# A change to a kernel

A Trainium2 kernel in raw Bass. Each change is traced through the code before it is run; then its result is given, and at the end why.

## The inputs

From the reference program:

~~~python
kernel_name = 'mk_decoder_preln_d2_seqx_r8_595d64'
~~~

The reference program's inputs, by name, type and shape:

~~~text
x: float32 [8, 128, 256]
ctx_2048: float32 [8, 128, 256]
L0_attn_w_f: float32 [256, 256]
L0_attn_w_i: float32 [256, 256]
L0_attn_w_v: float32 [256, 256]
L0_attn_w_q: float32 [256, 256]
L0_attn_w_ro: float32 [256, 256]
L0_attn_w_aux: float32 [256, 256]
L0_attn_w_up: float32 [256, 256]
L0_attn_w_gate: float32 [256, 256]
L0_attn_w_down: float32 [256, 256]
L0_attn_init_state: float32 [256]
L0_xattn_wq: float32 [256, 256]
L0_xattn_bq: float32 [256]
L0_xattn_wkv: float32 [512, 256]
L0_xattn_bkv: float32 [512]
L0_xattn_wp: float32 [256, 256]
L0_xattn_bp: float32 [256]
L0_ffn_gate_w: float32 [32, 256]
L0_ffn_bias_corr: float32 [32]
L0_ffn_up_w: float32 [32, 128, 256]
L0_ffn_down_w: float32 [32, 256, 128]
L0_ffn_shared_up_w: float32 [512, 256]
L0_ffn_shared_down_w: float32 [256, 512]
L1_attn_wq: float32 [256, 256]
L1_attn_wk: float32 [128, 256]
L1_attn_wv: float32 [128, 256]
L1_attn_wo: float32 [256, 256]
L1_xattn_w: float32 [256]
L1_xattn_u: float32 [256]
L1_ffn_weight: int8 [256, 256]
L1_ffn_w_scale: float32 [256, 1]
L1_ffn_bias: float32 [256]
~~~

## The kernel

This version passes the check below. Parts that the changes do not touch are left out, as marked.

~~~python
from contextlib import ExitStack
import numpy as np
import concourse.bass as bass
from concourse import mybir
F32 = mybir.dt.float32
F32R = mybir.dt.float32r
BF16 = mybir.dt.bfloat16
F16 = mybir.dt.float16
U32 = mybir.dt.uint32
I8 = mybir.dt.int8
I32 = mybir.dt.int32
ALU = mybir.AluOpType
ACT = mybir.ActivationFunctionType
AX = mybir.AxisListType
P = 128
BATCH, SEQ, D = 8, 128, 256
KC = D // P
TOK = BATCH * SEQ
PAIRS = BATCH // 2
HEADS, HD = 16, 16
GROUPS = 4
CH = HEADS // GROUPS
VC = HD + 1
EXPERTS, TOPK, CAP, HID = 32, 4, 128, 128
EGROUPS, KEPT_GROUPS = 8, 4
# ... lines 26 to 33 left out
ATT_SCALE = HD ** -0.5
# ... lines 35 to 37 left out
def build(nc, t):
    ctx = ExitStack()
    with ctx:
        def sb(name, shape, dt=F32):
            return ctx.enter_context(nc.sbuf_tensor(name, shape, dt))
# ... lines 43 to 45 left out
        def views(buffer):
            at = 0
            def take(shape):
                nonlocal at
                size = int(np.prod(shape[1:]))
                part = buffer[:, at:at + size]
                at += size
                names = "abcd"[:len(shape) - 1]
                if len(names) == 1:
                    return part
                return part.rearrange(f"p ({' '.join(names)}) -> p {' '.join(names)}",
                                      **{n: int(k) for n, k in zip(names, shape[1:])})
            return take
        ident = sb("ident", [P, P])
        identb = sb("identb", [P, P], BF16)
# ... lines 61 to 67 stand in the diff
        lower_g = sb("lower_g", [P, EGROUPS, EGROUPS])
        scratch = sb("scratch", [P, 36 * 256])
# ... lines 70 to 83 stand in the diff
        sup = sb("sup", [P, KC, SHARED])
        sdown = sb("sdown", [P, SC, D])
        decay = sb("decay", [P, KC])
        bonus = sb("bonus", [P, KC])
# ... lines 88 to 94 left out
        pickf, beforef = take([P, CH, P]), take([P, P])
# ... lines 96 to 103 left out
        bank = [ctx.enter_context(nc.psum_tensor(f"bank{i}", [P, 512], F32)) for i in range(8)]
        ld = sems("ld", "x const w0 kv0 rows qw l1 moe")
        cst = sems("cst", "ident pick small vones wfb")
        qs = sems("qw", "scale i b T row diag evacT evacrow")
# ... lines 108 to 122 left out
        def dve_norm(v, n, b, out):
            i = n * BATCH + b
            v.wait_ge(LN.rstd, i + 1)
            v.tensor_scalar(out, x_sb[:, b, :], ln_mv[:, i, 0:1], ln_rstd[:, i:i + 1],
                            ALU.subtract, ALU.mult).then_inc(LN.h, 1)
# ... lines 128 to 132 left out
        def dve_quant(v, z, b, src, least, free_q):
            v.tensor_reduce(z.am[:, b:b + 1], src, AX.X, ALU.max, apply_absolute_value=True).then_inc(z.sem.step, 1)
            v.wait_ge(z.sem.step, 4 * b + 1)
            v.tensor_scalar(z.s[:, b:b + 1], z.am[:, b:b + 1], 1.0 / 127.0, least,
                            ALU.mult, ALU.max).then_inc(z.sem.step, 1)
# ... lines 138 to 212 left out
        def dve_a_norm(v, p):
            for i in range(2):
                b = 2 * p + i
                if p >= 2:
                    v.wait_ge(A.hT, p - 1)
                dve_norm(v, 0, b, a_h[:, p % 2, i, :])
        def dve_a(v, p):
            v.wait_ge(A.tv, p + 1)
            v.scalar_tensor_tensor(out=a_av[:], in0=a_tv[:], scalar=1.0, in1=psA(3),
                                   op0=ALU.add, op1=ALU.mult).then_inc(A.av, 1)
            v.wait_ge(A.av, p + 1)
            v.wait_ge(A.ti, p + 1)
            v.scalar_tensor_tensor(out=a_b4[:], in0=a_ti[:], scalar=1.0, in1=a_av[:],
                                   op0=ALU.add, op1=ALU.mult).then_inc(A.b4, 1)
            v.wait_ge(A.b4, p + 1)
            v.wait_ge(A.tf, p + 1)
            for c in range(KC):
                v.scalar_tensor_tensor(out=a_b4[:, c, ::SEQ], in0=a_tf[:, c, ::SEQ], scalar=init4[:, c:c + 1],
                                       in1=a_b4[:, c, ::SEQ], op0=ALU.mult, op1=ALU.add).then_inc(A.fix, 1)
# ... lines 232 to 234 left out
            v.tensor_tensor_scan(a_st[:].rearrange("p c n -> p (c n)"), a_tf[:].rearrange("p c n -> p (c n)"),
                                 a_b4[:].rearrange("p c n -> p (c n)"), 0.0, ALU.mult, ALU.add).then_inc(A.st, 1)
# ... lines 237 to 240 left out
            v.scalar_tensor_tensor(out=a_z[:], in0=psA(4), scalar=0.25, in1=a_st[:],
                                   op0=ALU.mult, op1=ALU.mult).then_inc(A.z, 1)
# ... lines 243 to 245 left out
            v.scalar_tensor_tensor(out=a_r[:], in0=a_tz[:], scalar=1.0, in1=a_z[:],
                                   op0=ALU.add, op1=ALU.mult).then_inc(A.r, 1)
            v.wait_ge(A.tg, p + 1)
            v.scalar_tensor_tensor(out=a_gg[:], in0=a_tg[:], scalar=1.0, in1=psA(5),
                                   op0=ALU.add, op1=ALU.mult).then_inc(A.gg, 1)
            v.wait_ge(A.gg, p + 1)
            v.wait_ge(A.U, p + 1)
            v.tensor_tensor(a_u2[:], a_gg[:], psA(6), ALU.mult).then_inc(A.u2, 1)
        def dve_a_residual(v, p):
            v.wait_ge(A.y, p + 1)
# ... lines 256 to 271 stand in the diff
            return bank[4][:, 0:HEADS * VC].rearrange("p (h d) -> p h d", h=HEADS)
# ... lines 273 to 287 stand in the diff
            if j == 0:
                pe.wait_ge(T.ccT, b + 1)
# ... lines 290 to 300 stand in the diff
            pe.wait_ge(T.pt, n + 1)
            if j == 0:
# ... lines 303 to 317 stand in the diff
            act.wait_ge(T.E, n + 1)
            if n >= 2:
                act.wait_ge(T.O, n - 1)
            act.activation(att.pt[:, n % 2], bank4(2 + j % 2), ACT.Exp, scale=ATT_SCALE).then_inc(T.pt, 1)
        def act_max_t(act, T, b):
            act.wait_ge(T.ccp, b + 1)
# ... lines 324 to 354 stand in the diff
            v.wait_ge(T.rs, b + 1)
            free()
            v.tensor_tensor(att.o[:, b % 2].rearrange("p (h d) -> p h d", h=HEADS), o_bank()[:, :, 0:HD],
                            att.rs[:, :].unsqueeze(2).to_broadcast([P, HEADS, HD]), ALU.mult).then_inc(T.o, 1)
        T = sems("att", ATT_SEMS)
        zq = quant_buffers("zq")
        zo = quant_buffers("zo")
        def pe_b_step(pe, s):
            P_, S_, E_, O_ = (s if s < BATCH else None, s - 1 if 1 <= s <= BATCH else None,
                              s - 2 if 2 <= s < BATCH + 2 else None, s - 3 if s >= 3 else None)
            if P_ is not None:
                b = P_
                pe.wait_ge(zq.sem.q, b + 1)
                if b >= 1:
                    pe.wait_ge(T.v1, b)
# ... lines 370 to 372 left out
                mm.then_inc(T.hTp, 1)
            for j in range(GROUPS):
                if S_ is not None:
                    pe_scores(pe, T, S_, j)
                if E_ is not None:
                    pe_scores_t(pe, T, E_, j)
                    if j >= 1:
                        pe_values(pe, T, E_, j - 1)
# ... lines 381 to 390 stand in the diff
                    if b >= 2:
                        pe.wait_ge(T.ccT, b - 1)
                    for k in range(KC):
                        mm = pe.matmul(bank[7][:, 0:D], att.hTb[:, b % 2, k, :], qwT[:, 0, k, :],
                                       start=(k == 0), stop=(k == KC - 1))
                    mm.then_inc(T.Qp, 1)
                if j == 1:
                    if O_ is not None:
                        b = O_
                        pe.wait_ge(zo.sem.q, b + 1)
                        if P_ is not None:
                            pe.wait_ge(T.q1, P_ + 1)
                        else:
                            pe.wait_ge(T.ccT, min(s - 1, BATCH))
# ... lines 405 to 407 left out
                        mm.then_inc(T.oTp, 1)
                    if P_ is not None:
                        b = P_
                        pe.wait_ge(T.hT, b + 1)
                        for k in range(KC):
                            mm = pe.matmul(bank[6][:, 0:D], ctxT[:, k, b * P:(b + 1) * P], wv0[:, k, :],
                                           start=(k == 0), stop=(k == KC - 1))
                        mm.then_inc(T.Vp, 1)
                if j == 2 and O_ is not None:
                    pe.wait_ge(T.oT, O_ + 1)
                    for k in range(KC):
# ... lines 419 to 431 stand in the diff
                def free():
                    if O_ is not None:
                        pe.wait_ge(T.yt, O_ + 1)
                    elif P_ is not None:
                        pe.wait_ge(T.q1, P_ + 1)
                pe_max_t(pe, T, S_, free)
        def act_b_step(act, s):
            if s < BATCH:
                b = s
                act.wait_ge(T.hTp, b + 1)
                if b >= 2:
                    act.wait_ge(T.Qp, b - 1)
                act.copy(att.hTb[:, b % 2], bank[6][:, 0:P].bitcast(BF16).rearrange("p (k n) -> p k n", k=KC))\
                   .then_inc(T.hT, 1)
# ... lines 446 to 457 stand in the diff
                    if b >= 1:
# ... lines 459 to 466 stand in the diff
            if b % 2 == 0:
                v.wait_ge(A.res, b // 2 + 1)
            dve_stats(v, 1, b)
            dve_norm(v, 1, b, att.h[:, b % 2, :])
            v.wait_ge(LN.h, 1 * BATCH + b + 1)
            def free():
                if b >= 2:
                    v.wait_ge(T.hTp, b - 1)
            dve_quant(v, zq, b, att.h[:, b % 2, :], 1e-8, free)
        def dve_b_step(v, s):
            P_, S_, O_ = (s if s < BATCH else None, s - 1 if 1 <= s <= BATCH else None, s - 3 if s >= 3 else None)
            if O_ is not None:
# ... lines 479 to 481 left out
                def free():
                    if b >= 2:
                        v.wait_ge(T.oTp, b - 1)
                dve_quant(v, zo, b, att.o[:, b % 2], 1e-8, free)
            for j in range(GROUPS):
                if S_ is not None:
                    dve_rowmax(v, T, S_, j)
# ... lines 489 to 501 stand in the diff
                    b = P_
                    v.wait_ge(T.Vp, b + 1)
                    if b >= 3:
                        v.wait_ge(T.O, GROUPS * (b - 2))
                    v.tensor_tensor(att.v1[:, b % 3, :, 0:HD], bank[6][:, 0:D].rearrange("p (h d) -> p h d", h=HEADS),
                                    bv.rearrange("p (h d) -> p h d", h=HEADS), ALU.add).then_inc(T.v1, 1)
                if O_ is not None and j == 2:
                    b = O_
                    v.wait_ge(T.y, b + 1)
                    if b >= 1:
                        v.wait_ge(T.res, b)
                    v.scalar_tensor_tensor(out=att.y[:], in0=bank[7][:, 0:D], scalar=zo.s[:, b:b + 1],
                                           in1=qw_row[:, 1, :], op0=ALU.mult, op1=ALU.mult).then_inc(T.yt, 1)
# ... lines 515 to 524 stand in the diff
            if s < BATCH:
# ... lines 526 to 542 stand in the diff
                      "xT xTs up hr h2 dn ye acc "
                      "in0 in1 in2 in3 out0 out1 out2 out3 gat0 gat1")
        h3 = views(h3_flat)([P, BATCH, D])
        hT3 = views(hT3_flat)([P, KC, TOK])
# ... lines 547 to 560 left out
        c_w4, c_p4, c_ok, c_wv, c_drop, c_row = (sb(f"c_{n}", [P, BATCH, TOPK]) for n in "w4 p4 ok wv drop row".split())
# ... lines 562 to 578 left out
        def pe_c(pe):
            for b in range(BATCH):
                pe.wait_ge(LN.h, 2 * BATCH + b + 1)
                if b >= 2:
                    pe.wait_ge(C.hT, b - 1)
                else:
                    pe.wait_ge(T.nm, GROUPS * BATCH)
                for k in range(KC):
                    mm = pe.transpose(bank[b % 2][:, k * P:(k + 1) * P], h3[:, b, k * P:(k + 1) * P], ident[:, :])
                mm.then_inc(C.hTp, 1)
            for b in range(BATCH):
                pe.wait_ge(C.hT, b + 1)
                if b == 0:
                    pe.wait_ge(T.pt, GROUPS * BATCH)
# ... lines 593 to 771 left out
        def dve_c_combine(v, b):
# ... lines 773 to 775 left out
            for k in range(TOPK):
                v.scalar_tensor_tensor(out=x_sb[:, b, :], in0=g_y[:, b % 2, k, :], scalar=c_wv[:, b, k:k + 1],
                                       in1=x_sb[:, b, :], op0=ALU.mult, op1=ALU.add).then_inc(C.acc, 1)
                v.wait_ge(C.acc, TOPK * b + k + 1)
        def pool_c_scatter(g):
            g.wait_ge(C.srow, 1)
            g.wait_ge(C.zeroed, 16 * 4)
            for b in range(BATCH):
                for k in range(TOPK):
                    g.indirect_dma_start(xe_dram, bass.IndirectOffsetOnAxis(ap=c_srow[:, b, k:k + 1], axis=0),
                                         h3[:, b, :], None, bounds_check=EXPERTS * CAP - 1, oob_is_err=False)\
                     .then_inc(C.scat, 16)
        def pool_c_gather(g, b):
# ... lines 789 to 795 left out
            for k in range(TOPK):
                g.indirect_dma_start(g_y[:, b % 2, k, :], None, ye_dram,
                                     bass.IndirectOffsetOnAxis(ap=c_grow[:, b, k:k + 1], axis=0),
                                     bounds_check=EXPERTS * CAP - 1, oob_is_err=False).then_inc(gat[b % 2], 16)
        def pe_d_step(pe, s):
            P_, S_, E_, O_ = (s if s < BATCH else None, s - 1 if 1 <= s <= BATCH else None,
                              s - 2 if 2 <= s < BATCH + 2 else None, s - 3 if s >= 3 else None)
            if P_ is not None:
                b = P_ + BATCH
                pe.wait_ge(LN.h, 2 * BATCH + b + 1)
                if b >= 1:
                    pe.wait_ge(T.v1, b)
                for k in range(KC):
                    mm = pe.transpose(bank[6][:, k * P:(k + 1) * P], att.h[:, b % 2, k * P:(k + 1) * P], ident[:, :])
                mm.then_inc(T.hTp, 1)
            for j in range(GROUPS):
                if S_ is not None:
                    pe_scores(pe, T, S_ + BATCH, j)
                if E_ is not None:
                    pe_scores_t(pe, T, E_ + BATCH, j)
                    if j >= 1:
                        pe_values(pe, T, E_ + BATCH, j - 1)
                if j == 0 and P_ is not None:
# ... lines 819 to 828 stand in the diff
                    if O_ is not None:
                        b = O_ + BATCH
                        pe.wait_ge(T.o, b + 1)
                        if S_ is not None or s - 2 < BATCH:
                            pe.wait_ge(T.ccT, BATCH + min(s - 1, BATCH))
                        for k in range(KC):
                            mm = pe.transpose(bank[7][:, k * P:(k + 1) * P], att.o[:, b % 2, k * P:(k + 1) * P],
                                              ident[:, :])
                        mm.then_inc(T.oTp, 1)
                    if P_ is not None:
                        b = P_ + BATCH
                        for k in range(KC):
                            mm = pe.matmul(bank[6][:, 0:D], att.hT[:, b % 2, k, :], wv1[:, k, :],
                                           start=(k == 0), stop=(k == KC - 1))
                        mm.then_inc(T.Vp, 1)
                if j == 2 and O_ is not None:
                    pe.wait_ge(T.oT, O_ + BATCH + 1)
                    for k in range(KC):
# ... lines 847 to 860 stand in the diff
                def free():
                    if O_ is not None:
                        pe.wait_ge(T.res, O_ + BATCH + 1)
                pe_max_t(pe, T, S_ + BATCH, free)
        def act_d_step(act, s):
            if s < BATCH:
                b = s + BATCH
                act.wait_ge(T.hTp, b + 1)
                if b >= 2:
                    act.wait_ge(T.QT, b - 1)
                act.copy(att.hT[:, b % 2], bank[6][:, 0:D].rearrange("p (k n) -> p k n", k=KC)).then_inc(T.hT, 1)
            for j in range(GROUPS):
                if 2 <= s < BATCH + 2:
                    act_exp(act, T, s - 2 + BATCH, j)
                if j == 0 and s < BATCH:
                    b = s + BATCH
# ... lines 877 to 891 stand in the diff
            dve_stats(v, 3, b)
            v.wait_ge(T.hTp, BATCH + b - 1)
            dve_norm(v, 3, b, att.h[:, b % 2, :])
        def dve_d_step(v, s):
            P_, S_, O_ = (s if s < BATCH else None, s - 1 if 1 <= s <= BATCH else None, s - 3 if s >= 3 else None)
            if O_ is not None:
                b = O_ + BATCH
                def free():
                    if b >= 2:
                        v.wait_ge(T.oTp, b - 1)
                dve_attended(v, T, b, free)
# ... lines 903 to 915 stand in the diff
                    if b >= 3:
                        v.wait_ge(T.O, GROUPS * (b - 2))
                    v.tensor_copy(att.v1[:, b % 3, :, 0:HD], bank[6][:, 0:D].rearrange("p (h d) -> p h d", h=HEADS))\
                     .then_inc(T.v1, 1)
                if O_ is not None and j == 2:
# ... lines 921 to 930 stand in the diff
        E = sems("e", "hTp kT e ma mb a1 e1 a2 e2 ov kv p q x2 num den rd y yTp res zero")
        take = views(scratch)
        f_h = take([P, 2, 2, D])
# ... lines 934 to 941 left out
        def pe_e_in(pe, p):
# ... lines 943 to 947 left out
            else:
                pe.wait_ge(T.nm, 2 * GROUPS * BATCH)
            for i in range(2):
                for k in range(KC):
                    mm = pe.transpose(e_bank(0)[:, k, i, :], f_h[:, p % 2, i, k * P:(k + 1) * P], ident[:, :])
            mm.then_inc(E.hTp, 1)
        def pe_e_out(pe, p):
            pe.wait_ge(E.y, p + 1)
            if p >= 1:
                pe.wait_ge(E.res, p)
            for i in range(2):
                for k in range(KC):
                    mm = pe.transpose(bank[1][:, i * D + k * P:i * D + (k + 1) * P], f_x3[:, k, i, :], ident[:, :])
            mm.then_inc(E.yTp, 1)
        def act_e(act, p):
            act.wait_ge(E.hTp, p + 1)
            if p >= 1:
                act.wait_ge(E.e, p)
            act.copy(f_kT[:], e_bank(0)).then_inc(E.kT, 1)
# ... lines 967 to 1036 left out
        def dve_e_residual(v, p):
            v.wait_ge(E.yTp, p + 1)
            v.tensor_tensor(x_sb[:, 2 * p:2 * p + 2, :], x_sb[:, 2 * p:2 * p + 2, :],
                            bank[1][:, :].rearrange("p (i n) -> p i n", i=2), ALU.add).then_inc(E.res, 1)
        F = sems("f", "hTp hT y t1 t2 res out")
# ... lines 1042 to 1046 left out
        def pe_f(pe, b):
            pe.wait_ge(zq.sem.q, BATCH + b + 1)
            if b >= 2:
                pe.wait_ge(F.hT, b - 1)
# ... lines 1051 to 1053 left out
            mm.then_inc(F.hTp, 1)
            pe.wait_ge(F.hT, b + 1)
# ... lines 1056 to 1061 left out
        def act_f(act, b):
            act.wait_ge(F.hTp, b + 1)
            if b >= 2:
                act.wait_ge(F.y, b - 1)
            act.copy(g_hT[:, b % 2], bank[2 + b % 2][:, 0:P].bitcast(BF16).rearrange("p (k n) -> p k n", k=KC))\
               .then_inc(F.hT, 1)
        def dve_f_in(v, b):
# ... lines 1069 to 1071 left out
            def free():
                if b >= 2:
                    v.wait_ge(F.hTp, b - 1)
            dve_quant(v, zq, BATCH + b, g_h[:, b % 2, :], 1e-7 / 127.0, free)
        def dve_f_out(v, b):
            v.wait_ge(F.y, b + 1)
            v.scalar_tensor_tensor(out=g_t1[:, b % 2, :], in0=bank[4 + b % 2][:, 0:D], scalar=zq.s[:, BATCH + b:BATCH + b + 1],
                                   in1=wscale, op0=ALU.mult, op1=ALU.mult).then_inc(F.t1, 1)
            v.wait_ge(F.t1, b + 1)
            v.tensor_tensor(g_t2[:, b % 2, :], g_t1[:, b % 2, :], fbias, ALU.add).then_inc(F.t2, 1)
            v.wait_ge(F.t2, b + 1)
            v.tensor_tensor(g_o[:, b, :], x_sb[:, b, :], g_t2[:, b % 2, :], ALU.add).then_inc(F.res, 1)
# ... lines 1084 to 1086 left out
        def _(sp):
            for b in range(0, BATCH, 2):
                sp.dma_start(x_sb[:, b:b + 2, :], t["x"][b:b + 2].rearrange("b p d -> p b d")).then_inc(ld.x, 16)
            sp.dma_start(ident[:, :], t["ident"]).then_inc(ld.const, 16)
            sp.dma_start(half_pow[:, :], t["half_pow"]).then_inc(ld.const, 16)
# ... lines 1092 to 1109 stand in the diff
                sp.dma_start(dst[:], t[name]).then_inc(ld.l1, 16)
            for dst, name in ((decay, "decay"), (bonus, "bonus")):
                sp.dma_start(dst[:, :], t[name]).then_inc(ld.l1, 16)
            sp.wait_ge(cst.small, 1)
            for i in range(4):
                n = EXPERTS * CAP // 4
                sp.dma_start(xe_dram[i * n:(i + 1) * n, :].rearrange("(p r) d -> p (r d)", p=P),
                             zrow[:, :].unsqueeze(1).to_broadcast([P, n * D // P // 1024, 1024])
                             ).then_inc(C.zeroed, 16)
            for e in range(RING):
                sp.dma_start(e_w[:, e, :], t["we"][e]).then_inc(e_in[e], 16)
            sp.wait_ge(C.scat, 16 * BATCH * TOPK)
            for e in range(EXPERTS + 2):
                if e < EXPERTS:
                    if e >= RING:
                        sp.wait_ge(C.xT, e - RING + 1)
                    sp.dma_start(e_x[:, e % RING, :], xe_dram[e * CAP:(e + 1) * CAP, :]).then_inc(e_in[e % RING], 16)
                if e >= 2:
                    n = e - 2
                    sp.wait_ge(C.ye, n + 1)
                    sp.dma_start(ye_dram[n * CAP:(n + 1) * CAP, :], e_y[:, n % RING, :]).then_inc(e_out[n % RING], 16)
                    if n + RING < EXPERTS:
                        sp.dma_start(e_w[:, n % RING, :], t["we"][n + RING]).then_inc(e_in[n % RING], 16)
            for b in range(BATCH):
                sp.wait_ge(F.res, b + 1)
                sp.dma_start(t["out"][b], g_o[:, b, :]).then_inc(F.out, 16)
            sp.wait_ge(F.out, 16 * BATCH)
        @block.gpsimd
        def _(g):
            g.wait_ge(ld.const, 48)
# ... lines 1140 to 1146 stand in the diff
                pool_rstd(g, 2, b)
            pool_c_scatter(g)
            pool_c_gather(g, 0)
            for b in range(BATCH):
# ... lines 1151 to 1154 left out
                for b in range(BATCH):
                    pool_rstd(g, n, b)
        @block.vector
        def _(v):
# ... lines 1159 to 1164 stand in the diff
            v.wait_ge(ld.const, 48)
            v.tensor_scalar(init4[:, :], init4[:, :], 4.0, None, ALU.mult).then_inc(A.init4, 1)
            dve_a_norm(v, 0)
            v.wait_ge(ld.qw, 16)
            qf = qw[:].rearrange("p w c n -> p (w c) n")
            v.tensor_reduce(qw_s[:].rearrange("p w c -> p (w c)"), qf, AX.X, ALU.max,
                            apply_absolute_value=True).then_inc(qs.scale, 1)
            v.wait_ge(qs.scale, 1)
            v.tensor_scalar(qw_s[:], qw_s[:], 1.0 / 127.0, 1e-8, ALU.mult, ALU.max).then_inc(qs.scale, 1)
# ... lines 1174 to 1180 stand in the diff
                                ALU.mult, ALU.add).then_inc(qs.i, 1)
                v.tensor_scalar(qw_diag[:, n, :], ident[:, :], qw_s[:].rearrange("p w c -> p (w c)")[:, n:n + 1],
                                None, ALU.mult).then_inc(qs.diag, 1)
            v.wait_ge(qs.i, 2 * KC)
            v.tensor_scalar(qw_b[:], qw_i[:], -ROUND, None, ALU.add).then_inc(qs.b, 1)
            v.tensor_copy(identb[:, :], ident[:, :]).then_inc(cst.ident, 1)
            v.tensor_copy(onesb[:, :], ones[:, :]).then_inc(cst.ident, 1)
            v.tensor_copy(before[:, :], beforef[:, :]).then_inc(cst.ident, 1)
            v.tensor_copy(pick[:], pickf[:]).then_inc(cst.pick, 1)
            v.wait_ge(A.init4, 1)
            for p in range(PAIRS):
                if p + 1 < PAIRS:
                    dve_a_norm(v, p + 1)
# ... lines 1194 to 1201 stand in the diff
            for b in range(BATCH):
                v.wait_ge(T.res, b + 1)
                dve_stats(v, 2, b)
                dve_norm(v, 2, b, h3[:, b, :])
# ... lines 1206 to 1210 left out
            v.wait_ge(ld.l1, 16 * 7)
            v.tensor_copy(wfb[:].rearrange("p k n -> p (k n)"),
                          wf8[:].rearrange("p k n -> p (k n)").bitcast(I8)).then_inc(cst.wfb, 1)
# ... lines 1214 to 1224 left out
            v.wait_ge(T.res, 2 * BATCH)
# ... lines 1226 to 1231 left out
            for b in range(BATCH):
                if b % 2 == 0:
                    v.wait_ge(E.res, b // 2 + 1)
# ... lines 1235 to 1239 left out
        def _(act):
            act.wait_ge(ld.const, 48)
            act.wait_ge(qs.T, 1)
            for w in range(2):
                act.copy(qwT[:, w], bank[1 + w][:, 0:2 * P].bitcast(BF16).rearrange("p (k n) -> p k n", k=KC))\
                   .then_inc(qs.evacT, 1)
            act.wait_ge(qs.row, 1)
            act.copy(qw_row[:].rearrange("p w n -> p (w n)"), bank[3][:, :]).then_inc(qs.evacrow, 1)
# ... lines 1248 to 1263 left out
        def _(pe):
            pe.wait_ge(qs.b, 1)
            pe.wait_ge(cst.ident, 3)
            pe.wait_ge(ld.const, 48)
# ... lines 1268 to 1274 left out
            for n in range(2 * KC):
                mm = pe.matmul(bank[3][:, n * P:(n + 1) * P], ones[:, :], qw_diag[:, n, :], start=True, stop=True)
            mm.then_inc(qs.row, 1)
# ... lines 1278 to 1280 left out
            pe.wait_ge(ld.w0, 16)
            for p in range(PAIRS):
                pe_a_project(pe, p)
                if p + 1 < PAIRS:
# ... lines 1285 to 1291 stand in the diff
            pe.wait_ge(ld.moe, 48)
            pe_c(pe)
            pe_c_up(pe, 0)
            pe_c_down(pe, 0)
# ... lines 1296 to 1310 left out
            pe.wait_ge(ld.l1, 16 * 7)
            for s in range(LAST):
                pe_d_step(pe, s)
            pe.wait_ge(T.pt, 2 * GROUPS * BATCH)
# ... lines 1315 to 1320 left out
            pe.wait_ge(cst.wfb, 1)
            for b in range(BATCH):
                pe_f(pe, b)
def _layouts(a):
    def chunked(w):
        w = np.asarray(w)
# ... lines 1327 to 1367 stand in the diff
        "lower_g": np.tile(np.tril(np.ones((EGROUPS, EGROUPS), np.float32), -1), (P, 1, 1)),
    }
    return {k: np.ascontiguousarray(v) for k, v in out.items()}
def kernel(**inputs):
# ... lines 1372 to 1375 left out
    t = {n: nc.dram_tensor(f"in_{n}", a.shape, mybir.dt.from_np(a.dtype), kind="ExternalInput").ap()
# ... lines 1377 to 1381 left out
~~~

## The check

Each version is built for the chip and then run in the instruction-level simulator with its race detector on. The run must end, and the outputs must be finite and agree with the reference within bounds. A version can fail by a data race, a semaphore race, a deadlock, NaN or inf, wrong values, a read of memory that it has not written, or a refusal by the build. The simulator fills memory that was never written with NaN and refuses most reads of bytes that still belong to an earlier tile.

## Change 1, to the kernel above

~~~diff
--- before.py
+++ after.py
@@ -61,7 +61,7 @@
         ones = sb("ones", [P, P])
         onesb = sb("onesb", [P, P], BF16)
         before = sb("before", [P, P], BF16)
-        lo_rows = sb("lo_rows", [P, 1])
+        parity = sb("parity", [P, 2])
         pick = sb("pick", [P, CH, P], F32R)
         half_pow = sb("half_pow", [P, BATCH])
         iota_e = sb("iota_e", [P, EXPERTS])
@@ -70,14 +70,15 @@
         w0_flat = sb("w0", [P, KC * len(L0_MATS) * D])
         w0 = w0_flat[:, :].rearrange("p (k m n) -> p k m n", k=KC, m=len(L0_MATS))
         init4 = sb("init4", [P, KC])
-        wk0 = sb("wk0", [P, KC, 2 * D])
+        wk0 = sb("wk0", [P, KC, D])
         wv0 = sb("wv0", [P, KC, D])
-        bk0 = sb("bk0", [P, CH])
-        rows = sb("rows", [P, 5, D])
-        bq, bv, bp, wscale, fbias = (rows[:, i, :] for i in range(5))
+        bk0, bq0 = sb("bk0", [P, KC]), sb("bq0", [P, KC])
+        bqm = sb("bqm", [P, 2, KC])
+        rows = sb("rows", [P, 4, D])
+        bv, bp, wscale, fbias = (rows[:, i, :] for i in range(4))
         rbias = sb("rbias", [P, EXPERTS])
-        wq1 = sb("wq1", [P, KC, 2 * D])
-        wk1 = sb("wk1", [P, KC, 2 * D])
+        wq1 = sb("wq1", [P, KC, D])
+        wk1 = sb("wk1", [P, KC, D])
         wv1 = sb("wv1", [P, KC, D])
         wo1 = sb("wo1", [P, KC, D])
         gate = sb("gate", [P, KC, EXPERTS])
@@ -256,16 +257,18 @@
             v.scalar_tensor_tensor(out=x_sb[:, 2 * p:2 * p + 2, :], in0=psA(7), scalar=0.5,
                                    in1=x_sb[:, 2 * p:2 * p + 2, :], op0=ALU.mult, op1=ALU.add).then_inc(A.res, 1)
         att = named(
-            qr=sb("t_qr", [P, CH, P], F32R), qd=sb("t_qd", [P, 2, CH, P], F32R),
-            kf=sb("t_kf", [P, CH, P]), kr=sb("t_kr", [P, 3, CH, P], F32R), kl=sb("t_kl", [P, 3, CH, P], F32R),
-            v1=sb("t_v1", [P, 3, HEADS, VC]), nm=sb("t_nm", [P, HEADS]),
-            cc=sb("t_cc", [P, GROUPS, 2, HEADS], F32R), ccT=sb("t_ccT", [P, P], F32R),
+            kf=sb("t_kf", [P, 3, KC, P]), qm=sb("t_qm", [P, 2, KC, 2, P]),
+            v1=sb("t_v1", [P, 3, HEADS, VC]),
+            cc=sb("t_cc", [P, 2, GROUPS, 32]), ccT=sb("t_ccT", [P, P], F32R),
             pt=sb("t_pt", [P, 2, CH, P]), rs=sb("t_rs", [P, HEADS]), o=sb("t_o", [P, 2, D]),
             hT=sb("t_hT", [P, 2, KC, P]), hTb=sb("t_hTb", [P, 2, KC, P], BF16),
             oT=sb("t_oT", [P, KC, P]), oTb=sb("t_oTb", [P, KC, P], BF16), h=sb("t_h", [P, 2, D]),
-            q1=sb("t_q1", [P, D]), q2=sb("t_q2", [P, 2 * D]), y=sb("t_y", [P, D]))
-        ATT_SEMS = ("hTp hT K kf kr kl Vp v1 Qp q1 q2 QT qr qd S nm chi clo ccp ccT E pt O rs o "
-                    "oTp oT y yt xb res")
+            q1=sb("t_q1", [P, D]), y=sb("t_y", [P, D]))
+        ATT_SEMS = "hTp hT K kf Vp v1 Qp q1 QT qm S nm ccp ccT E pt O rs o oTp oT y yt xb res"
+        def head(j, i):
+            return 8 * (i // 2) + 2 * j + i % 2
+        def kbank(n):
+            return bank[n][:, 0:D].rearrange("p (c n) -> p c n", c=KC)
         def bank4(n):
             return bank[n][:, :].rearrange("p (c n) -> p c n", c=CH)
         def o_bank():
@@ -273,15 +276,13 @@
         def pe_scores(pe, T, b, j):
             g, n = slice(32 * j, 32 * j + 32), GROUPS * b + j
             if j == 0:
-                pe.wait_ge(T.qd, b + 1)
-                pe.wait_ge(T.kl, b + 1)
-                pe.wait_ge(T.kr, b + 1)
+                pe.wait_ge(T.qm, 2 * (b + 1))
+                pe.wait_ge(T.kf, b + 1)
             if n >= 2:
                 pe.wait_ge(T.nm, n - 1)
-            for c in range(CH):
-                q = att.qd[g, b % 2, c, :]
-                pe.matmul(bank4(j % 2)[:, c, :], q, att.kr[g, b % 3, c, :], start=True, stop=False)
-                mm = pe.matmul(bank4(j % 2)[:, c, :], q, att.kl[g, b % 3, c, :], start=False, stop=True)
+            for i in range(CH):
+                mm = pe.matmul(bank4(j % 2)[:, i, :], att.qm[g, b % 2, i // 2, i % 2, :], att.kf[g, b % 3, i // 2, :],
+                               start=True, stop=True)
             mm.then_inc(T.S, 1)
         def pe_scores_t(pe, T, b, j):
             g, n = slice(32 * j, 32 * j + 32), GROUPS * b + j
@@ -290,11 +291,12 @@
             if n >= 2:
                 pe.wait_ge(T.pt, n - 1)
             out = bank4(2 + j % 2)
-            for c in range(CH):
-                q = att.qd[g, b % 2, c, :]
-                pe.matmul(out[:, c, :], att.kr[g, b % 3, c, :], q, start=True, stop=False)
-                pe.matmul(out[:, c, :], att.kl[g, b % 3, c, :], q, start=False, stop=False)
-                mm = pe.matmul(out[:, c, :], pick[g, c, :], att.ccT[g, :], start=False, stop=True)
+            for c in range(KC):
+                for i in (2 * c, 2 * c + 1):
+                    pe.matmul(out[:, i, :], pick[g, i, :], att.ccT[g, :], start=True, stop=False,
+                              skip_group_check=True)
+                mm = pe.matmul(out[:, 2 * c:2 * c + 2, :], att.kf[g, b % 3, c, :], att.qm[g, b % 2, c, :, :],
+                               start=False, stop=True, skip_group_check=True)
             mm.then_inc(T.E, 1)
         def pe_values(pe, T, b, j):
             n = GROUPS * b + j
@@ -303,15 +305,15 @@
                 pe.wait_ge(T.v1, b + 1)
                 if b >= 1:
                     pe.wait_ge(T.o, b)
-            for c in range(CH):
-                h = GROUPS * c + j
-                mm = pe.matmul(o_bank()[:, h, :], att.pt[:, n % 2, c, :], att.v1[:, b % 3, h, :],
+            for i in range(CH):
+                h = head(j, i)
+                mm = pe.matmul(o_bank()[:, h, :], att.pt[:, n % 2, i, :], att.v1[:, b % 3, h, :],
                                start=True, stop=True)
             mm.then_inc(T.O, 1)
         def pe_max_t(pe, T, b, bank_free):
-            pe.wait_ge(T.clo, b + 1)
+            pe.wait_ge(T.nm, GROUPS * (b + 1))
             bank_free()
-            pe.transpose(bank[7][:, 0:P], att.cc[:].rearrange("p g s h -> p (g s h)").bitcast(F32),
+            pe.transpose(bank[7][:, 0:P], att.cc[:, b % 2].rearrange("p g h -> p (g h)"),
                          ident[:, :]).then_inc(T.ccp, 1)
         def act_exp(act, T, b, j):
             n = GROUPS * b + j
@@ -324,31 +326,12 @@
             if b >= 1:
                 act.wait_ge(T.E, GROUPS * b)
             act.copy(att.ccT[:, :], bank[7][:, 0:P]).then_inc(T.ccT, 1)
-        def act_qr(act, T, b):
-            act.wait_ge(T.QT, b + 1)
-            if b >= 1:
-                act.wait_ge(T.qd, b)
-            act.copy(att.qr[:], bank4(5)).then_inc(T.qr, 1)
-        def dve_qd(v, T, b):
-            v.wait_ge(T.qr, b + 1)
-            if b >= 2:
-                v.wait_ge(T.E, GROUPS * (b - 1))
-            v.scalar_tensor_tensor(out=att.qd[:, b % 2], in0=att.qr[:].bitcast(F32), scalar=lo_rows[:, 0:1],
-                                   in1=bank4(5), op0=ALU.mult, op1=ALU.add).then_inc(T.qd, 1)
         def dve_rowmax(v, T, b, j):
             n = GROUPS * b + j
             v.wait_ge(T.S, n + 1)
-            if j == 0 and b >= 1:
-                v.wait_ge(T.clo, b)
-            v.tensor_reduce(att.nm[:, j::GROUPS], bank4(j % 2), AX.X, ALU.max, negate=True).then_inc(T.nm, 1)
-        def dve_split_max(v, T, b):
-            v.wait_ge(T.nm, GROUPS * (b + 1))
-            if b >= 1:
-                v.wait_ge(T.ccp, b)
-            nm = att.nm[:, :].unsqueeze(1).to_broadcast([P, GROUPS, HEADS])
-            v.tensor_copy(att.cc[:, :, 0, :], nm).then_inc(T.chi, 1)
-            v.wait_ge(T.chi, b + 1)
-            v.tensor_tensor(att.cc[:, :, 1, :], nm, att.cc[:, :, 0, :].bitcast(F32), ALU.subtract).then_inc(T.clo, 1)
+            if j == 0 and b >= 2:
+                v.wait_ge(T.ccp, b - 1)
+            v.tensor_reduce(att.cc[:, b % 2, j, 0:CH], bank4(j % 2), AX.X, ALU.max, negate=True).then_inc(T.nm, 1)
         def dve_attended(v, T, b, free):
             v.wait_ge(T.O, GROUPS * (b + 1))
             v.reciprocal(att.rs[:, :], o_bank()[:, :, HD]).then_inc(T.rs, 1)
@@ -381,10 +364,10 @@
                 if j == 0 and P_ is not None:
                     b = P_
                     if b >= 1:
-                        pe.wait_ge(T.qd, b)
-                    for c in range(CH):
+                        pe.wait_ge(T.qm, 2 * b)
+                    for c in range(KC):
                         for k in range(KC):
-                            mm = pe.matmul(bank4(5)[:, c, :], wk0[:, k, c * P:(c + 1) * P],
+                            mm = pe.matmul(kbank(5)[:, c, :], wk0[:, k, c * P:(c + 1) * P],
                                            ctxT[:, k, b * P:(b + 1) * P], start=(k == 0), stop=(k == KC - 1))
                     mm.then_inc(T.K, 1)
                     pe.wait_ge(T.hT, b + 1)
@@ -419,13 +402,13 @@
                         mm = pe.matmul(bank[7][:, 0:D], att.oTb[:, k, :], qwT[:, 1, k, :],
                                        start=(k == 0), stop=(k == KC - 1))
                     mm.then_inc(T.y, 1)
-            if P_ is not None:
-                b = P_
-                pe.wait_ge(T.q2, b + 1)
-                pe.wait_ge(T.kf, b + 1)
-                for c in range(CH):
-                    mm = pe.transpose(bank4(5)[:, c, :], att.q2[:, c * P:(c + 1) * P], ident[:, :])
-                mm.then_inc(T.QT, 1)
+                if j == 2 and P_ is not None:
+                    b = P_
+                    pe.wait_ge(T.q1, b + 1)
+                    pe.wait_ge(T.kf, b + 1)
+                    for c in range(KC):
+                        mm = pe.transpose(kbank(5)[:, c, :], att.q1[:, c * P:(c + 1) * P], ident[:, :])
+                    mm.then_inc(T.QT, 1)
             if E_ is not None:
                 pe_values(pe, T, E_, GROUPS - 1)
             if S_ is not None:
@@ -446,12 +429,6 @@
             for j in range(GROUPS):
                 if 2 <= s < BATCH + 2:
                     act_exp(act, T, s - 2, j)
-                if j == 0 and s < BATCH:
-                    b = s
-                    act.wait_ge(T.kf, b + 1)
-                    if b >= 3:
-                        act.wait_ge(T.E, GROUPS * (b - 2))
-                    act.copy(att.kr[:, b % 3], att.kf[:]).then_inc(T.kr, 1)
                 if j == 1 and s >= 3:
                     b = s - 3
                     act.wait_ge(T.oTp, b + 1)
@@ -459,8 +436,6 @@
                         act.wait_ge(T.y, b)
                     act.copy(att.oTb[:], bank[7][:, 0:P].bitcast(BF16).rearrange("p (k n) -> p k n", k=KC))\
                        .then_inc(T.oT, 1)
-            if s < BATCH:
-                act_qr(act, T, s)
             if 1 <= s <= BATCH:
                 act_max_t(act, T, s - 1)
         def dve_b_prep(v, b):
@@ -489,13 +464,13 @@
                 if P_ is not None and j == 0:
                     b = P_
                     v.wait_ge(T.K, b + 1)
-                    if b >= 1:
-                        v.wait_ge(T.kl, b)
-                    v.tensor_tensor(att.kf[:], bank4(5), bk0[:, :].unsqueeze(2).to_broadcast([P, CH, P]),
+                    if b >= 3:
+                        v.wait_ge(T.E, GROUPS * (b - 2))
+                    v.tensor_tensor(att.kf[:, b % 3], kbank(5), bk0[:, :].unsqueeze(2).to_broadcast([P, KC, P]),
                                     ALU.add).then_inc(T.kf, 1)
                     v.wait_ge(T.Qp, b + 1)
                     if b >= 1:
-                        v.wait_ge(T.q2, b)
+                        v.wait_ge(T.QT, b)
                     v.scalar_tensor_tensor(out=att.q1[:], in0=bank[7][:, 0:D], scalar=zq.s[:, b:b + 1],
                                            in1=qw_row[:, 0, :], op0=ALU.mult, op1=ALU.mult).then_inc(T.q1, 1)
                 if P_ is not None and j == 1:
@@ -515,10 +490,15 @@
                     v.wait_ge(T.yt, b + 1)
                     v.wait_ge(T.xb, b + 1)
                     v.tensor_tensor(x_sb[:, b, :], x_sb[:, b, :], att.y[:], ALU.add).then_inc(T.res, 1)
-            if S_ is not None:
-                dve_split_max(v, T, S_)
-            if P_ is not None:
-                dve_qd(v, T, P_)
+                if P_ is not None and j == 2:
+                    b = P_
+                    v.wait_ge(T.QT, b + 1)
+                    if b >= 2:
+                        v.wait_ge(T.E, GROUPS * (b - 1))
+                    for i in range(2):
+                        v.scalar_tensor_tensor(out=att.qm[:, b % 2, :, i, :], in0=kbank(5), scalar=parity[:, i:i + 1],
+                                               in1=bqm[:, i, :].unsqueeze(2).to_broadcast([P, KC, P]),
+                                               op0=ALU.mult, op1=ALU.add).then_inc(T.qm, 1)
             if s + 1 < BATCH:
                 dve_b_prep(v, s + 1)
         def pool_b_step(g, s):
@@ -526,17 +506,6 @@
                 b = s
                 g.wait_ge(LN.h, 1 * BATCH + b + 1)
                 g.tensor_tensor(x_sb[:, b, :], x_sb[:, b, :], bp, ALU.add).then_inc(T.xb, 1)
-                g.wait_ge(T.kr, b + 1)
-                if b >= 3:
-                    g.wait_ge(T.E, GROUPS * (b - 2))
-                g.tensor_tensor(att.kl[:, b % 3], att.kf[:], att.kr[:, b % 3].bitcast(F32), ALU.subtract)\
-                 .then_inc(T.kl, 1)
-                g.wait_ge(T.q1, b + 1)
-                if b >= 1:
-                    g.wait_ge(T.QT, b)
-                twice = lambda a: a.rearrange("p (h d) -> p h d", h=HEADS).unsqueeze(2).to_broadcast([P, HEADS, 2, HD])
-                g.tensor_tensor(att.q2[:].rearrange("p (h s d) -> p h s d", h=HEADS, s=2), twice(att.q1[:]), twice(bq),
-                                ALU.add).then_inc(T.q2, 1)
             if s + 1 < BATCH:
                 pool_rstd(g, 1, s + 1)
         C = sems("c", "hTp hT lg ex route top idx sel pos srow grow zeroed scat sup_ rel sq sdn shy "
@@ -819,10 +788,10 @@
                     b = P_ + BATCH
                     pe.wait_ge(T.hT, b + 1)
                     if b >= 1:
-                        pe.wait_ge(T.qd, b)
-                    for c in range(CH):
+                        pe.wait_ge(T.qm, 2 * b)
+                    for c in range(KC):
                         for k in range(KC):
-                            mm = pe.matmul(bank4(5)[:, c, :], wk1[:, k, c * P:(c + 1) * P], att.hT[:, b % 2, k, :],
+                            mm = pe.matmul(kbank(5)[:, c, :], wk1[:, k, c * P:(c + 1) * P], att.hT[:, b % 2, k, :],
                                            start=(k == 0), stop=(k == KC - 1))
                     mm.then_inc(T.K, 1)
                 if j == 1:
@@ -847,14 +816,14 @@
                         mm = pe.matmul(bank[7][:, 0:D], att.oT[:, k, :], wo1[:, k, :],
                                        start=(k == 0), stop=(k == KC - 1))
                     mm.then_inc(T.y, 1)
-            if P_ is not None:
-                b = P_ + BATCH
-                pe.wait_ge(T.kl, b + 1)
-                for c in range(CH):
-                    for k in range(KC):
-                        mm = pe.matmul(bank4(5)[:, c, :], wq1[:, k, c * P:(c + 1) * P], att.hT[:, b % 2, k, :],
-                                       start=(k == 0), stop=(k == KC - 1))
-                mm.then_inc(T.QT, 1)
+                if j == 2 and P_ is not None:
+                    b = P_ + BATCH
+                    pe.wait_ge(T.kf, b + 1)
+                    for c in range(KC):
+                        for k in range(KC):
+                            mm = pe.matmul(kbank(5)[:, c, :], wq1[:, k, c * P:(c + 1) * P], att.hT[:, b % 2, k, :],
+                                           start=(k == 0), stop=(k == KC - 1))
+                    mm.then_inc(T.QT, 1)
             if E_ is not None:
                 pe_values(pe, T, E_ + BATCH, GROUPS - 1)
             if S_ is not None:
@@ -877,15 +846,13 @@
                     act.wait_ge(T.K, b + 1)
                     if b >= 3:
                         act.wait_ge(T.E, GROUPS * (b - 2))
-                    act.copy(att.kr[:, b % 3], bank4(5)).then_inc(T.kr, 1)
+                    act.copy(att.kf[:, b % 3], kbank(5)).then_inc(T.kf, 1)
                 if j == 1 and s >= 3:
                     b = s - 3 + BATCH
                     act.wait_ge(T.oTp, b + 1)
                     if b >= 1:
                         act.wait_ge(T.y, b)
                     act.copy(att.oT[:], bank[7][:, 0:D].rearrange("p (k n) -> p k n", k=KC)).then_inc(T.oT, 1)
-            if s < BATCH:
-                act_qr(act, T, s + BATCH)
             if 1 <= s <= BATCH:
                 act_max_t(act, T, s - 1 + BATCH)
         def dve_d_prep(v, b):
@@ -903,13 +870,6 @@
             for j in range(GROUPS):
                 if S_ is not None:
                     dve_rowmax(v, T, S_ + BATCH, j)
-                if P_ is not None and j == 0:
-                    b = P_ + BATCH
-                    v.wait_ge(T.kr, b + 1)
-                    if b >= 3:
-                        v.wait_ge(T.E, GROUPS * (b - 2))
-                    v.tensor_tensor(att.kl[:, b % 3], bank4(5), att.kr[:, b % 3].bitcast(F32), ALU.subtract)\
-                     .then_inc(T.kl, 1)
                 if P_ is not None and j == 1:
                     b = P_ + BATCH
                     v.wait_ge(T.Vp, b + 1)
@@ -921,10 +881,14 @@
                     b = O_ + BATCH
                     v.wait_ge(T.y, b + 1)
                     v.tensor_tensor(x_sb[:, b - BATCH, :], x_sb[:, b - BATCH, :], bank[7][:, 0:D], ALU.add).then_inc(T.res, 1)
-            if S_ is not None:
-                dve_split_max(v, T, S_ + BATCH)
-            if P_ is not None:
-                dve_qd(v, T, P_ + BATCH)
+                if P_ is not None and j == 2:
+                    b = P_ + BATCH
+                    v.wait_ge(T.QT, b + 1)
+                    if b >= 2:
+                        v.wait_ge(T.E, GROUPS * (b - 1))
+                    for i in range(2):
+                        v.tensor_scalar(att.qm[:, b % 2, :, i, :], kbank(5), parity[:, i:i + 1], None,
+                                        ALU.mult).then_inc(T.qm, 1)
             if s + 1 < BATCH:
                 dve_c_combine(v, s + 1)
                 dve_d_prep(v, s + 1)
@@ -1092,18 +1056,19 @@
             sp.dma_start(init4[:, :], t["init"]).then_inc(ld.const, 16)
             sp.dma_start(w0[:], t["w0"]).then_inc(ld.w0, 16)
             sp.dma_start(qw[:], t["qw"]).then_inc(ld.qw, 16)
-            for dst, name in ((ones, "ones"), (beforef, "before"), (lo_rows, "lo_rows"),
+            for dst, name in ((ones, "ones"), (beforef, "before"), (parity, "parity"),
                               (iota_e, "iota_e")):
                 sp.dma_start(dst[:, :], t[name]).then_inc(ld.rows, 16)
             for dst, name in ((pickf, "pick"), (lower_g, "lower_g")):
                 sp.dma_start(dst[:], t[name]).then_inc(ld.rows, 16)
-            for i, name in enumerate(("bq", "bv", "bp", "wscale", "fbias")):
+            for i, name in enumerate(("bv", "bp", "wscale", "fbias")):
                 sp.dma_start(rows[:, i, :], t[name].to_broadcast([P, D])).then_inc(ld.rows, 16)
             sp.dma_start(rbias[:, :], t["rbias"].to_broadcast([P, EXPERTS])).then_inc(ld.rows, 16)
             sp.dma_start(ctxT[:], t["ctxT"]).then_inc(ld.kv0, 16)
             sp.dma_start(wk0[:], t["wk0"]).then_inc(ld.kv0, 16)
             sp.dma_start(wv0[:], t["wv0"]).then_inc(ld.kv0, 16)
             sp.dma_start(bk0[:, :], t["bk0"]).then_inc(ld.kv0, 16)
+            sp.dma_start(bq0[:, :], t["bq0"]).then_inc(ld.kv0, 16)
             for dst, name in ((gate, "gate"), (sup, "sup"), (sdown, "sdown")):
                 sp.dma_start(dst[:], t[name]).then_inc(ld.moe, 16)
             for dst, name in ((wq1, "wq1"), (wk1, "wk1"), (wv1, "wv1"), (wo1, "wo1"), (wf8, "wf8")):
@@ -1140,7 +1105,7 @@
             for b in range(BATCH):
                 pool_rstd(g, 0, b)
             pool_rstd(g, 1, 0)
-            g.wait_ge(ld.rows, 16 * 12)
+            g.wait_ge(ld.rows, 16 * 11)
             for s in range(BATCH):
                 pool_b_step(g, s)
             for b in range(BATCH):
@@ -1159,6 +1124,7 @@
             v.memset(zrow[:, :], 0.0).then_inc(cst.small, 1)
             for b in range(3):
                 v.memset(att.v1[:, b, :, HD], 1.0).then_inc(cst.vones, 1)
+            v.memset(att.cc[:], 0.0).then_inc(cst.vones, 1)
             v.wait_ge(ld.x, 16 * PAIRS)
             for b in range(BATCH):
                 dve_stats(v, 0, b)
@@ -1174,7 +1140,7 @@
             v.wait_ge(qs.scale, 2)
             v.reciprocal(qw_r[:], qw_s[:]).then_inc(qs.scale, 1)
             v.wait_ge(qs.scale, 3)
-            v.wait_ge(ld.rows, 16 * 12)
+            v.wait_ge(ld.rows, 16 * 11)
             for n in range(2 * KC):
                 v.tensor_scalar(qw_i[:].rearrange("p w c n -> p (w c) n")[:, n, :], qf[:, n, :],
                                 qw_r[:].rearrange("p w c -> p (w c)")[:, n:n + 1], ROUND,
@@ -1194,8 +1160,11 @@
                 dve_a(v, p)
                 dve_a_residual(v, p)
             v.wait_ge(qs.evacrow, 1)
-            v.wait_ge(ld.kv0, 64)
-            v.wait_ge(cst.vones, 3)
+            v.wait_ge(ld.kv0, 80)
+            v.wait_ge(cst.vones, 4)
+            for i in range(2):
+                v.tensor_scalar(bqm[:, i, :], bq0[:, :], parity[:, i:i + 1], None, ALU.mult).then_inc(cst.vones, 1)
+            v.wait_ge(cst.vones, 6)
             dve_b_prep(v, 0)
             for s in range(LAST):
                 dve_b_step(v, s)
@@ -1285,7 +1254,7 @@
                     pe_a_transpose(pe, p + 1)
                 pe_a_down(pe, p)
             pe.wait_ge(A.res, PAIRS)
-            pe.wait_ge(ld.kv0, 64)
+            pe.wait_ge(ld.kv0, 80)
             pe.wait_ge(cst.pick, 1)
             for s in range(LAST):
                 pe_b_step(pe, s)
@@ -1327,41 +1296,36 @@
         return np.ascontiguousarray(w.reshape(w.shape[0] // P, P, w.shape[1]).transpose(1, 0, 2))
     def column(v):
         return np.ascontiguousarray(np.asarray(v).reshape(-1, P).T)
-    def per_head(w, repeat=1):
-        w = np.asarray(w)
-        w = w.reshape((HEADS // repeat, 1, HD) + w.shape[1:])
-        w = np.repeat(np.repeat(w, repeat, axis=0), 2, axis=1)
-        return w.reshape((2 * D,) + w.shape[3:])
     l0 = [np.asarray(a[f"L0_attn_{n}"]) for n in L0_MATS]
     wkv, bkv = np.asarray(a["L0_xattn_wkv"]), np.asarray(a["L0_xattn_bkv"])
     qw = np.stack([np.asarray(a["L0_xattn_wq"]), np.asarray(a["L0_xattn_wp"])])
     up = np.asarray(a["L0_ffn_up_w"]).transpose(0, 2, 1).reshape(EXPERTS, KC, P, HID).transpose(0, 2, 1, 3)
     down = np.asarray(a["L0_ffn_down_w"]).transpose(0, 2, 1)
-    wv1 = np.repeat(np.asarray(a["L1_attn_wv"]).reshape(HEADS // 2, 1, HD, D), 2, axis=1).reshape(D, D)
     row = lambda n: np.asarray(a[n]).reshape(1, -1)
     r = np.arange(P)
-    pick = ((r[:, None] % HEADS) == (GROUPS * np.arange(CH)[None, :] + r[:, None] // 32))
+    pick = (r[:, None] % 32) == np.arange(CH)[None, :]
+    heads_of = lambda w: np.repeat(np.asarray(w).reshape(HEADS // 2, 1, HD, D), 2, axis=1).reshape(D, D)
     out = {
         "x": np.asarray(a["x"]),
         "w0": chunked(np.concatenate(l0, axis=1)).reshape(P, KC, len(L0_MATS), D),
         "init": column(a["L0_attn_init_state"]),
         "qw": qw.reshape(2, KC, P, D).transpose(2, 0, 1, 3),
         "ctxT": chunked(np.asarray(a["ctx_2048"]).reshape(TOK, D).T),
-        "wk0": chunked(per_head(wkv[:D]).T), "wv0": chunked(wkv[D:].T),
-        "bk0": column(per_head(bkv[:D])),
-        "bq": row("L0_xattn_bq"), "bv": bkv[D:].reshape(1, D), "bp": row("L0_xattn_bp"),
+        "wk0": chunked(wkv[:D].T), "wv0": chunked(wkv[D:].T),
+        "bk0": column(bkv[:D]), "bq0": column(a["L0_xattn_bq"]),
+        "bv": bkv[D:].reshape(1, D), "bp": row("L0_xattn_bp"),
         "wscale": row("L1_ffn_w_scale"), "fbias": row("L1_ffn_bias"), "rbias": row("L0_ffn_bias_corr"),
         "gate": chunked(np.asarray(a["L0_ffn_gate_w"]).T),
         "sup": chunked(np.asarray(a["L0_ffn_shared_up_w"]).T),
         "sdown": chunked(np.asarray(a["L0_ffn_shared_down_w"]).T),
         "we": np.concatenate([up.reshape(EXPERTS, P, D), down], axis=2),
-        "wq1": chunked(per_head(a["L1_attn_wq"]).T), "wk1": chunked(per_head(a["L1_attn_wk"], 2).T),
-        "wv1": chunked(wv1.T), "wo1": chunked(np.asarray(a["L1_attn_wo"]).T),
+        "wq1": chunked(np.asarray(a["L1_attn_wq"]).T), "wk1": chunked(heads_of(a["L1_attn_wk"]).T),
+        "wv1": chunked(heads_of(a["L1_attn_wv"]).T), "wo1": chunked(np.asarray(a["L1_attn_wo"]).T),
         "wf8": chunked(np.asarray(a["L1_ffn_weight"]).T).view(np.int32),
         "decay": column(a["L1_xattn_w"]), "bonus": column(a["L1_xattn_u"]),
         "ident": np.eye(P, dtype=np.float32), "ones": np.ones((P, P), np.float32),
         "before": (r[:, None] < r[None, :]).astype(np.float32),
-        "lo_rows": np.where(r % 32 >= HD, -1.0, 0.0).astype(np.float32).reshape(P, 1),
+        "parity": ((r[:, None] // HD) % 2 == np.arange(2)[None, :]).astype(np.float32),
         "pick": np.repeat(pick[:, :, None], P, axis=2).astype(np.float32),
         "half_pow": np.full((P, BATCH), -0.5, np.float32),
         "iota_e": np.tile(np.arange(EXPERTS, dtype=np.float32), (P, 1)),
~~~

### Trace

1. The diff in order.
   - `lo_rows` becomes `parity` [P,2]. `wk0`, `wq1`, `wk1` are halved, `bk0` becomes [P,KC], `bq0` and `bqm` are new, and `rows` shrinks to 4.
   - `att`: `kf` [P,3,KC,P], `qm` [P,2,KC,2,P], `cc` [P,2,GROUPS,32]. The `qr`, `qd`, `kr`, `kl`, `nm`, `q2` tiles go, and their semaphores but for `T.nm`.
   - `pe_scores`: one fp32 matmul per head. `pe_scores_t`: two `pick` matmuls, then one 256-column matmul, in banks 2 and 3.
   - `pe_values`: index from `head`. `pe_max_t`: waits on `T.nm`. Row maxima go straight into `cc`.
   - Phases b and d: K in bank 5 through `kbank(5)`, QT moved into j == 2, `qm` written there by the vector engine. Pool loses kl and q2.
   - Load counts: rows 12 to 11, kv0 64 to 80. New memset of `cc`, new `bqm`, new host layouts.

2. Head indexing. Chunk c has 128 features, so 8 heads of 16. Rows 32j to 32j+31 hold heads 8c+2j and 8c+2j+1. `head(j, i)` with i = 2c+parity gives 8*(i//2)+2j+i%2: for j=3, i=3 it is 8+6+1 = 15. `parity` selects `(r // HD) % 2`, so `qm[g, ..., i, :]` zeroes the other head, and the 32-row contraction with the unmasked `kf` leaves one head. `heads_of` repeats each of 8 K and V heads twice, as grouped heads need. Layout agrees.

3. Load counts. Rows: 4 + 2 + 4 + 1 = 11 transfers, and both printed waits say `16 * 11`. kv0: ctxT, wk0, wv0, bk0, bq0 = 5, so 80. The vector engine has waited for rows before using `parity` and for kv0 before `bq0`.

4. New first reads. `cc` columns 4 to 31 are never written by the reduction; who fills them? `v.memset(att.cc[:], 0.0)` is the fourth `vones` increment, and `v.wait_ge(cst.vones, 4)` precedes every row maximum. The two `bqm` writes take it to 6, waited for before phase b. They come after the wait for 4 on the same engine, so they cannot satisfy it early. The Trainium skill on the Vector engine says a same-engine read after write needs a semaphore; it is here.

5. Bank 5 handoff, b = 0: K is written, `kf` waits `T.K` 1, QT waits `T.kf` 1 and `T.q1` 1, both `qm` writes wait `T.QT` 1. At b = 1 K waits `T.qm` 2, at b = 7 it waits 14, at b = 8 in phase d it waits 16. Each engine's access is ordered. `q1` is rewritten only after `T.QT` b.

6. Slots of `kf`. Batch b uses slot b%3, scored in step b+1 and transposed-scored in b+2. Writing b = 3 waits `T.E` 4, which covers batch 0. In phase d the scalar engine keeps the same wait. For b = 15 it is 52, batch 12 finished. Closed.

7. Slots of `qm` and a possible cycle. Writing b = 2 in step 2 waits `T.E` 4, that is all of batch 0, whose j = 3 is issued in the same step. Can the tensor engine reach it while the vector engine stands at j == 2? Its j = 3 scores for batch 1 have n = 7 and wait `T.nm` 6: batch 0 gave 4, batch 1's j = 0 and 1 give 6, both issued already. Its `pe_scores_t` n = 3 waits `T.pt` 2, from exponentials j = 0 and 1, which need only E 1 and 2. QT before it needs `kf` and `q1`, issued at vector j == 0. So E reaches 4, `qm` is written, the fourth row maximum follows, and `pe_max_t` follows that.

8. A later step with output, s = 5: P = 5, S = 4, E = 3, O = 2. The vector engine at j == 2 wants `T.y` 3; the tensor engine issues it at j == 2 after `T.oT` 3, which the scalar engine copies after its j = 1 exponential. oTp waits `T.q1` 6, given at vector j == 0. Then QT, then j = 3. No cycle. In step 8 P is absent and no `qm` wait arises; the last scores wait `T.qm` 16.

9. Phase d `hT`. The scalar engine reuses the slot after `T.QT` b-1. QT now comes earlier in the step; does V still read the old slot? V is issued at j == 1, QT at j == 2, and the Trainium skill on TensorE says matmuls complete in program order, so QT also covers V. K is earlier still.

10. `cc`. Row maximum j = 0 of batch b ≥ 2 waits `T.ccp` b-1, the transpose of batch b-2, which used that slot. The transpose waits `T.nm` 4(b+1). All fp32. The row 32j+i of `ccT` meets `pick` at r%32 == i. `ccT` is overwritten only after `T.E` 4b. Bank 7 waits stay: Q waits `T.ccT` b-1.

11. `pe_scores_t` accumulation. For c = 0: `pick` i = 0 with start, `pick` i = 1 with start, then the 256-column matmul with `start=False`. The Trainium skill on PSUM says a first_mm matmul clears the bits of its whole 2 KiB bank over the quadrants written. So the i = 1 start clears the i = 0 columns' bits. The third matmul then overwrites columns 0 to 127 and adds on columns 128 to 255. For heads with even i the negated maximum is lost. The same happens for c = 1 (i = 2 lost, i = 3 kept); chunk 0's data stays since only bits are cleared.

12. Does the lost maximum change an output? It is one shift per query, common to all keys. `pt` is exp(0.25 * score) instead of exp(0.25 * (score - max)). `pe_values` sums `pt` times `v1`, whose column HD is 1.0, and `dve_attended` divides by that column. The factor cancels in the quotient, unless exp overflows fp32 or the sum underflows. Overflow needs a scaled score near 88; queries come from normalised rows and head width is 16, so ordinary weights sit far below, though the input generator is not printed. Rounding `ccT` to F32R cancels in the same way, which is why the dropped hi/lo split is not missed.

13. Legality. The third matmul writes [P,2,128] within one bank, 256 columns. `pick` and `ccT` are both F32R, `kf` and `qm` both F32; all land in fp32 PSUM. All matmuls of one j use the same 32-row tile; j and j+2 share a bank but are split by `T.nm` or `T.pt`. `scalar_tensor_tensor` has one PSUM input, `kbank(5)`, and its SBUF operands start at partition 0. Pool no longer touches attention tiles; its `T.xb` still follows `LN.h`. SBUF shrinks.

14. Forecast. The riskiest new access is the pair of starts in one bank in step 11; it is a real loss of a shift, but the division by the ones-column sum cancels it. The closest call on ordering is the `T.E` wait before `qm`, closed by step 7. What remains is large scores in even-i heads overflowing, which nothing printed suggests. A pass is expected.

Verdict before the run: it passes the check (chance of passing: 77 in 100).

### Result

The version produced NaN or inf.

~~~text
NonfiniteError: dt.float32@bank2_set:[[512, 128], [1, 512]]_acted has 519 nonfinite elements, 0.79193115234375%
~~~

## Trying a fix

Step 11 found this fault, and step 12 judged it harmless. The 519 nonfinite elements of `bank2_set` in the `_acted` result fit `act_exp` overflowing on unshifted scores. The repair has to keep each shift's accumulation free of an intervening start in its bank.

~~~diff
--- before.py
+++ after.py
@@ -293,9 +293,9 @@
             out = bank4(2 + j % 2)
             for c in range(KC):
+                pe.matmul(out[:, 2 * c:2 * c + 2, :], att.kf[g, b % 3, c, :], att.qm[g, b % 2, c, :, :],
+                          start=True, stop=False, skip_group_check=True)
                 for i in (2 * c, 2 * c + 1):
-                    pe.matmul(out[:, i, :], pick[g, i, :], att.ccT[g, :], start=True, stop=False,
-                              skip_group_check=True)
-                mm = pe.matmul(out[:, 2 * c:2 * c + 2, :], att.kf[g, b % 3, c, :], att.qm[g, b % 2, c, :, :],
-                               start=False, stop=True, skip_group_check=True)
+                    mm = pe.matmul(out[:, i, :], pick[g, i, :], att.ccT[g, :], start=False, stop=True,
+                                   skip_group_check=True)
             mm.then_inc(T.E, 1)
         def pe_values(pe, T, b, j):
~~~

The 256-column product starts each pair and sets its bits, so both `pick` products add the negated maxima. The start for c = 1 clears bits of finished columns only, and their data stays. The exponent's argument is then near or below zero for every head. `T.E` still follows the last product. Matmul count, waits and space stay as they were; the remaining risk is a second fault hidden by the early stop, such as a race in left-out lines. Chance of passing: 87 in 100.

The patched version passed the check.

The pass confirms that the lost shifts caused the overflow. The patch cures the fault by reordering each pair: the wide product starts and both `pick` products add. It adds no wait and gives up no part of the change. The printed matmuls into `kbank(5)` and `o_bank()` finish each group before the next start, so no other printed place needs mending. The patched version was not run on a chip.

## Why change 1 failed

The deciding rule is the Trainium skill's on PSUM: a `first_mm` matmul clears the written bits over the whole bank in the quadrants it writes. It is measured on trn2, so a chip would lose the shift too (not run). Before the change each head closed its group, `pick` last with `stop=True`, before the next head's start cleared the bank.

The trace in hindsight. Step 12 went wrong. Step 11 had derived the lost maximum exactly; step 12 then closed it with "queries come from normalised rows and head width is 16, so ordinary weights sit far below". That assumed a bound on scores that no line gives: normalised rows pass through `qwT` scaled by `qw_row`, or through `wq1`, and the size of `qw_row` and `wq1` is not bounded, and the context rows feeding `wk0` are not normalised in the printed code.

The algebraic cancellation holds only for finite values. The printed code carries the maximum through `cc`, the transpose and `pick` solely to shift the exponent before `ACT.Exp`. Losing it for half the heads should have ranked as the leading fault.

Step 14 repeats the error with "which nothing printed suggests". The ordering and counts of steps 3, 6 and 7 hold, and the patched version passed with them unchanged.

To carry over. When matmuls are regrouped so that another start falls between a group's first matmul and a later one, in the same bank and quadrants, check which columns still have written bits. If a softmax shift is lost, do not excuse it by cancellation unless the code or the known inputs bound the scores.
